# A change to a kernel

A Trainium2 kernel in raw Bass. Each change is traced through the code before it is run; then its result is given, and at the end why.

## The inputs

From the reference program:

~~~python
kernel_name = 'mk_macaron_d1_jaxref_r8_b66e17'
~~~

The reference program's inputs, by name, type and shape:

~~~text
L0_attn_x: float32 [4, 512, 128]
L0_attn_ln1_g: float32 [128]
L0_attn_ln1_b: float32 [128]
L0_attn_wq: float32 [128, 128]
L0_attn_wk: float32 [128, 128]
L0_attn_wv: float32 [128, 128]
L0_attn_wo: float32 [128, 128]
L0_attn_ln2_g: float32 [128]
L0_attn_ln2_b: float32 [128]
L0_attn_w1: float32 [128, 512]
L0_attn_w2: float32 [512, 128]
L0_ffn_router_W: float32 [128, 8]
L0_ffn_router_b: float32 [8]
L0_ffn_W1: float32 [8, 128, 512]
L0_ffn_b1: float32 [8, 512]
L0_ffn_W2: float32 [8, 512, 128]
L0_ffn_b2: float32 [8, 128]
~~~

## The kernel

This version passes the check below. Parts that the changes do not touch are left out, as marked.

~~~python
import numpy as np
import concourse.bass as bass
from concourse import mybir
from contextlib import ExitStack
P = 128
D = 128
B = 4
S = 512
TOK = B * S
T = TOK // P
GT = S // P
NG = T // GT
NE = 8
# ... lines 14 to 19 left out
NT = (TOK + NE * (P - 1)) // P
NV = NG * NE
TPE = TOK // P
TPE_BITS = TPE.bit_length() - 1
# ... lines 24 to 26 left out
PARTS = 2
NV1 = PARTS * NE
SURE = (TOK - S - NE * (P - 1) + P - 1) // P
CODES = NE * TPE + 1
ALIGNED = 32
MEAN_AT, RSTD_AT, TOK_AT, LG_AT = D, D + 1, D + 2, D + 4
PW = LG_AT + NE
# ... lines 34 to 36 left out
FIRST = 3
# ... lines 38 to 40 left out
DEEP = 4
# ... lines 42 to 48 left out
EPS = 1e-5
MAGIC = 1.5 * 2.0 ** 23
# ... lines 51 to 54 left out
def macaron_kernel(nc, x_d, g1_d, b1_d, wq_d, wk_d, wv_d, wo_d, g2_d, b2_d, w1_d, w2_d,
                   rw_d, rb_d, ew1_d, eb1_d, ew2_d, eb2_d, out_d):
    f32, bf16, f16 = mybir.dt.float32, mybir.dt.bfloat16, mybir.dt.float16
    i16, i32, u32 = mybir.dt.int16, mybir.dt.int32, mybir.dt.uint32
# ... lines 59 to 69 left out
    with ctx:
        def sb(name, shape, dt=f32):
            return ctx.enter_context(nc.sbuf_tensor(name, shape, dt))
# ... lines 73 to 82 left out
        avar = sb("avar", [P, T, 2])
        alog = sb("alog", [P, T, 2])
        aguess = sb("aguess", [P, T, 2])
        astep = sb("astep", [P, GT, 2])
# ... lines 87 to 100 left out
        ones_bf = sb("ones_bf", [P, P], bf16)
        before = sb("before", [P, P], bf16)
# ... lines 103 to 106 left out
        tileid = sb("tileid", [P, NT])
        token1 = sb("token1", [P, T])
        mhalf = sb("mhalf", [P, GT, 2])
        sel_end = sb("sel_end", [NV, NG, NE])
# ... lines 111 to 114 left out
        whole1 = sb("whole1", [1, NV1])
        ecapb = sb("ecapb", [P, GT, NE], bf16)
        ones_v = sb("ones_v", [NV, P])
# ... lines 118 to 123 left out
        oh = sb("oh", [P, T, NE], bf16)
        psum_e = sb("psum_e", [P, T])
        gate = sb("gate", [P, T])
        eid = sb("eid", [P, NT], i32)
        codei = sb("codei", [P, NT], i32)
# ... lines 129 to 133 left out
        hits = sb("hits", [P, 1])
        sums = sb("sums", [P, NG, NE])
# ... lines 136 to 145 left out
        ewc_own = sb("ewc_own", [P, UNROLL, CW])
        xT = sb("xT", [D, RING, P])
        hT = sb("hT", [P, RING, F])
        ysb = sb("ysb", [P, NT, D])
        Yg = xnT
        pay = sb("pay", [P, T, PW])
        ohsum = sb("ohsum", [P, NE], bf16)
        posu1 = sb("posu1", [P, T], u32)
# ... lines 154 to 159 stand in the diff
        h1 = sb("h1", [P, 2, GT, D])
        h1T = sb("h1T", [D, 2, S])
        eqrq = sb("eqrq", [D, 2, 2, S])
        eq, rq = eqrq[:, 0, :, :], eqrq[:, 1, :, :]
        Xp = eqrq[:, :, :, :].rearrange("p a b s -> p (a b s)")[:, 0:UNROLL * PW].rearrange("p (u w) -> p u w", w=PW)
        phiq = sb("phiq", [D, 2, S])
        ek = sb("ek", [P, 2, GT, D])
# ... lines 167 to 177 left out
        bank = [ctx.enter_context(nc.psum_tensor(f"bank{i}", [P, 512], f32)) for i in range(8)]
# ... lines 179 to 188 left out
        dve_chain = sem("dve_chain")
# ... lines 190 to 194 left out
        rstd_ready = sem("rstd_ready")
# ... lines 196 to 209 left out
        hits_ps = sem("hits_ps")
        hits_ready = sem("hits_ready")
        counts_ps = sem("counts_ps")
        tcol_ready = sem("tcol_ready")
        steps_ps = sem("steps_ps")
        inv_ready = sem("inv_ready")
        code_ps = sem("code_ps")
# ... lines 217 to 237 left out
        a_var = sem("a_var")
        a_log = sem("a_log")
        a_guess = sem("a_guess")
# ... lines 241 to 271 left out
        w2_ps = sem("w2_ps")
        x3_ready = sem("x3_ready")
# ... lines 274 to 281 left out
        list_ready = sem("list_ready")
        codes_ready = sem("codes_ready")
# ... lines 284 to 293 left out
        LN = [(kind, b) for kind in ("m0", "l", "m1") for b in range(B)]
        LN_AT = {k: i + 1 for i, k in enumerate(LN)}
# ... lines 296 to 301 left out
        def load_list(eng, table, most):
            return nc.values_load_multi_w_load_instructions(
                table, [eng.engine], min_val=0, max_val=most,
                skip_runtime_bounds_check_because="the engine that makes the table clamps all of it to this range")[1]
# ... lines 306 to 324 left out
        def ups_before_down(m, k):
            first = k + 2 if m == 0 and k > DEEP else k + 1
# ... lines 327 to 331 left out
        def row_bank(b, j):
            if b + 2 < B:
                return bank[6 + b % 2]
            return bank[((6, 7, 2, 4), (7, 6, 1, 3))[b - (B - 2)][j]]
# ... lines 336 to 339 left out
        def _(sp):
            for g in range(NG):
                sp.dma_start(x[:, g * GT:(g + 1) * GT, :], x_v[:, g, :, :]).then_inc(x_in[g], 16)
            sp.dma_start(rb[:, :], rb_d.unsqueeze(0).broadcast_to([P, NE])).then_inc(rb_in, 16)
            sp.dma_start(eb1r[:, :], eb1_d.rearrange("e (c p) -> (e c) p", p=P)).then_inc(eb_in, 16)
            sp.dma_start(ew[:, :, B2_AT:W2_AT], eb2_d.unsqueeze(0).broadcast_to([P, NE, D])).then_inc(ew_in, 16)
            sp.dma_start(ew[:, :, W1_AT:W1_AT + F], ew1_d.rearrange("e p f -> p e f")).then_inc(ew_in, 16)
            load_w2(sp, range(NE - W2_BY_ACT))
# ... lines 348 to 351 left out
            def load_weights(t, e):
                sp.dma_start(ewc[t.ahead], ew[:, bass.ds(e, 1), 0:CW].squeeze(1)).then_inc(ewc_in[t.ahead], 16)
            def store_slots(k):
                sp.dma_start(slot_scr_v[:, k, :], ysb[:, k, :]).then_inc(y_stored[group_of(k)], 16)
            sp.wait_ge(whole_ready, 1)
            codes = load_list(sp, codei[0:1, 0:NT], NE * TPE - 1)
            sp.wait_ge(ew_in, 16 * 2)
            sp.wait_ge(ebias_ready, 1)
            for k in range(NT):
                t = Tile(k)
                if k == 1:
                    sp.wait_ge(g_in[0], 16)
                if k >= FIRST:
                    sp.wait_ge(xg_T, max(1, k - LEAD))
                if k >= UNROLL:
                    sp.wait_ge(y_ready, 1 + k - UNROLL)
                    store_slots(k - UNROLL)
                load_weights(t, expert_of(codes[k]))
            for n, k in enumerate(range(NT - UNROLL, NT)):
                sp.wait_ge(y_ready, 1 + k)
                store_slots(k)
                for out, src in attention_weights[2 * n:2 * n + 2]:
                    sp.dma_start(out, src).then_inc(w_in if n < 4 else ffw_in, 16)
            sp.wait_ge(fill_ready, FILL_PARTS)
            sp.wait_ge(yb_in[NG - 1], 16 * GT)
            for at in range(0, FILL, T * D):
# ... lines 378 to 388 stand in the diff
                if k == FIRST + 1:
                    for g in range(NG):
                        sp.wait_ge(scattered[g], 16 * GT)
                    for n in range(SURE, UNROLL):
                        load_rows(sp, Tile(n), codes[n])
                if k >= UNROLL:
                    sp.wait_ge(out_done[t.ahead], 16 * t.round)
                    load_rows(sp, t, codes[k])
                    sp.wait_ge(o_ready, 1 + k - UNROLL)
                sp.wait_ge(xg_T, NT + max(1, k - LEAD))
                load_weights(t, expert_of(codes[k]))
            for u in range(UNROLL):
                sp.wait_ge(out_done[u], 16 * uses(u))
        @block.gpsimd
        def _(pool):
            chain = [0]
            def link(ins):
                chain[0] += 1
                ins.then_inc(pool_chain, 1)
                pool.wait_ge(pool_chain, chain[0])
            g = nc.gpsimd
            g.memset(ident[:, :], 0.0).then_inc(pool_chain, 1)
            g.memset(ones_bf[:, :], 1.0).then_inc(pool_chain, 1)
# ... lines 412 to 415 left out
            g.memset(sel_end[:, :, :], 1.0).then_inc(pool_chain, 1)
# ... lines 417 to 419 left out
            g.memset(add_step[:, 1:2], float(TPE)).then_inc(pool_chain, 1)
            g.memset(ones_v[:, :], 1.0).then_inc(pool_chain, 1)
            g.memset(whole[:, :], (P - 1.0) / P - 0.498046875).then_inc(pool_chain, 1)
            g.memset(whole1[:, NE:NV1], -0.498046875).then_inc(pool_chain, 1)
            g.memset(whole1[:, 0:NE], (P - 1.0) / P - 0.498046875).then_inc(pool_chain, 1)
# ... lines 425 to 451 left out
            def first_rstd(n):
# ... lines 453 to 455 left out
                g.tensor_tensor(out=rstd[:, ts, 0:1], in0=vin[:, n % 2, :, 0:1], in1=mhalf[:, :, 0:1], op=ALU.pow
                                ).then_inc(rstd_ready, 1)
            def normaliser(at):
                kind, n = LN[at]
                pool.wait_ge(stats_ready, at + 1)
                a, ts = at % 2, slice(n * GT, (n + 1) * GT)
                v = pay[:, ts, RSTD_AT:RSTD_AT + 1] if kind == "m1" else mv[:, ts, 1:2]
                g.tensor_scalar(vin[:, a, :, 0:1], v, 1.0, EPS, ALU.mult, ALU.add).then_inc(pool_chain, 1)
                chain[0] += 1
                if kind == "m1":
                    pool.wait_ge(pool_chain, chain[0])
                    g.tensor_tensor(out=v, in0=vin[:, a, :, 0:1], in1=mhalf[:, :, 0:1], op=ALU.pow).then_inc(rstd_ready, 1)
                    return
                if kind == "l":
                    g.tensor_scalar(nmean[:, a, :, :], mv[:, ts, 0:1], -1.0, None, ALU.mult).then_inc(pool_chain, 1)
                    chain[0] += 1
                    pool.wait_ge(pool_chain, chain[0])
                    link(g.tensor_tensor(out=rstd[:, ts, 0:1], in0=vin[:, a, :, 0:1], in1=mhalf[:, :, 0:1], op=ALU.pow))
                    g.tensor_tensor(out=shift[:, ts, 0:1], in0=rstd[:, ts, 0:1], in1=nmean[:, a, :, :],
                                    op=ALU.mult).then_inc(rstd_ready, 1)
                    return
                pool.wait_ge(pool_chain, chain[0])
                g.tensor_tensor(out=rstd[:, ts, 0:1], in0=vin[:, a, :, 0:1], in1=mhalf[:, :, 0:1], op=ALU.pow
                                ).then_inc(rstd_ready, 1)
# ... lines 480 to 509 left out
            g.memset(pay[:, :, TOK_AT + 1:LG_AT], 0.0).then_inc(pay_ready, 1)
# ... lines 511 to 552 left out
            def second_rows(b):
                pool.wait_ge(rstd_ready, LN_AT["l", b])
# ... lines 555 to 558 left out
                for t in range(b * GT, (b + 1) * GT):
                    last = g.tensor_scalar(h1[:, b % 2, t % GT, :], xi[:, t, :], rstd[:, t, 0:1], shift[:, t, 0:1],
                                           ALU.mult, ALU.add)
                last.then_inc(h2_by_pool, 1)
            def residuals(b):
# ... lines 564 to 567 left out
                g.tensor_tensor(out=xi[:, b * GT:(b + 1) * GT, :], in0=xi[:, b * GT:(b + 1) * GT, :],
                                in1=x[:, b * GT:(b + 1) * GT, :], op=ALU.add).then_inc(res_ready, 1)
            def scatter_rows(b, part=range(GT)):
                pool.wait_ge(pos_ready, b + 1)
                for j in part:
                    t = b * GT + j
                    g.indirect_dma_start(out=row_scr, out_offset=bass.IndirectOffsetOnAxis(ap=posu1[:, t:t + 1], axis=0),
                                         in_=pay[:, t, :], in_offset=None).then_inc(scattered[b], 16)
# ... lines 576 to 584 left out
            for b in range(B):
# ... lines 586 to 588 left out
            g.tensor_scalar(gb[:, 2:4], gb[:, 2:4], 10.0, None, ALU.mult).then_inc(gb_ready, 1)
            first_rows(2)
            g.tensor_scalar(ew[:, :, B1_AT:W2_AT], ew[:, :, B1_AT:W2_AT], 0.5, None, ALU.mult).then_inc(b2_halved, 1)
            first_rows(3)
            normaliser(LN_AT["l", 0] - 1)
            second_rows(0)
            normaliser(LN_AT["l", 1] - 1)
            residuals(0)
            normaliser(LN_AT["l", 2] - 1)
            second_rows(2)
            residuals(1)
            normaliser(LN_AT["l", 3] - 1)
            residuals(2)
# ... lines 602 to 613 stand in the diff
            A = nc.scalar.activation
            def take_xn(m, g):
                act.wait_ge(xnT_ps, m * NG + g + 1)
                A(xnT[:, g * GT:(g + 1) * GT, :], bank[xn_bank(m, g)][:, :], ACT.Copy).then_inc(xnT_ready, 1)
            def take_last_xn():
                for n, bk in enumerate((0, 4)):
                    act.wait_ge(xnT_ps, 2 * NG + n)
                    A(xnT[:, T - GT + 2 * n:T - GT + 2 * n + 2, :], bank[bk][:, 2 * n * P:(2 * n + 2) * P], ACT.Copy
                      ).then_inc(xnT_ready, 1)
            def exponentials():
                act.wait_ge(lg_ready, picks(0))
                A(ex[:, :, :], lg[:, :, :], ACT.Exp).then_inc(ex_ready, 1)
            def chances(k):
                t = Tile(k)
                act.wait_ge(xp_in[t.ahead], 16 * (1 + t.round))
                A(ex1[:, t.ahead, :], Xp[:, t.ahead, LG_AT:PW], ACT.Exp).then_inc(ex1_ready, 1)
            def experts(m):
                for k in range(NT):
# ... lines 632 to 634 left out
                    for c in range(FC):
                        if k + 1 == NT and c % 2 == 0:
                            act.wait_ge(last_ps, m * FC // 2 + 1 + c // 2)
                        last = A(hT[:, t.slot, c * P:(c + 1) * P], up_bank(k, c)[:, c * P:(c + 1) * P],
                                 ACT.Relu, scale=0.5 if m else 1.0, bias=ewc[t.ahead][:, B1_AT + c:B1_AT + c + 1])
# ... lines 640 to 646 left out
            def normal1(b, part=range(GT)):
                act.wait_ge(a_ready, b + 1)
                for j in part:
                    t = b * GT + j
                    last = A(h1[:, b % 2, j, :], x[:, t, :], ACT.Identity, scale=rstd[:, t, 1:2], bias=shift[:, t, 1:2])
                if part[-1] == (GT // 2 if b == 0 else GT) - 1:
                    last.then_inc(h1_ready, 1)
            def guess_rstd(b):
                ts = slice(b * GT, (b + 1) * GT)
                act.wait_ge(a_var, 2 * (b + 1))
# ... lines 657 to 662 stand in the diff
                    last = A(xn[:, t, :], x[:, t, :], ACT.Identity, scale=rstd[:, t, 0:1], bias=shift[:, t, 0:1])
                last.then_inc(xn_ready, 1)
            def store_xn(g):
                if g == POOL_ROWS:
                    act.wait_ge(xn_by_pool, 1)
                else:
                    act.wait_ge(xn_ready, 1 + g - (g > POOL_ROWS))
                act.dma_start(xn_scr_v[:, g, :, :], xn[:, g * GT:(g + 1) * GT, :]).then_inc(xn_stored[g], 16)
            def row_hits():
                act.wait_ge(const_ready, 12)
                act.wait_ge(rf_ready, 1)
                for n, t in enumerate(range(T - ROWS_BY_ACT, T)):
                    last = A(off_row[:, n, :], rowid[:, :], ACT.Abs, scale=-1.0, bias=rf[:, t:t + 1])
                last.then_inc(off_ready, 1)
                act.wait_ge(off_ready, 1)
                for n, t in enumerate(range(T - ROWS_BY_ACT, T)):
                    A(inr[:, t, :], off_row[:, n, :], ACT.Relu, scale=minus_token1[:, t:t + 1], bias=token1[:, t:t + 1]
                      ).then_inc(inr_by_act, 1)
            act.dma_start(rw[:, :], rw_d).then_inc(rw_in, 16)
            nc.scalar.preload_act_table_set("natural_log_exp_and_others")
# ... lines 683 to 697 left out
            def norm1(b):
                act.wait_ge(h1T_ps, b + 1)
                A(h1T[:, b % 2, :], bank[0][:, :], ACT.Identity, scale=gb[:, 0:1], bias=gb[:, 1:2]
                  ).then_inc(h1T_ready, 1)
            def attention_input(b):
                act.wait_ge(a_ready, b + 1)
                for t in range(b * GT, (b + 1) * GT):
                    last = A(xi[:, t, :], x[:, t, :], ACT.Identity, scale=rstd[:, t, 0:1], bias=shift[:, t, 0:1])
                last.then_inc(xi_ready, 1)
            def take_kv(b):
# ... lines 708 to 710 left out
                A(rk[:, s, :, :], bank[3][:, :].rearrange("p (t d) -> p t d", d=D), ACT.Relu).then_inc(k_out, 1)
                act.wait_ge(v_ps, b + 1)
                A(vx[:, s, :, 0:D], bank[4][:, :].rearrange("p (t d) -> p t d", d=D), ACT.Copy).then_inc(v_out, 1)
            def take_q(b, attention=None):
# ... lines 715 to 719 left out
                A(rq[:, s, :], bank[2][:, :], ACT.Relu).then_inc(q_out, 1)
            def normal2(b):
                act.wait_ge(rstd_ready, LN_AT["l", b])
# ... lines 723 to 731 left out
            def lookup(b, chunks=range(FC)):
                for c in chunks:
                    act.wait_ge(level_ready, b * FC + c + 1)
                    A(actT[:, b % 2, c, :], level[:, c, :], ACT.Gelu_apprx_tanh, scale=0.1).then_inc(act_ready, 1)
            def take_att(b):
                act.wait_ge(attT_ps, b + 1)
                A(attT[:, b % 2, :], bank[1][:, :], ACT.Copy).then_inc(attT_ready, 1)
# ... lines 739 to 764 left out
            normal2(3)
            lookup(1, range(2))
            norm2(2)
            lookup(1, range(2, FC))
            norm2(3)
            lookup(2, range(2))
            take_xn(1, 0)
            lookup(2, range(2, FC))
# ... lines 773 to 783 stand in the diff
                load_rows(act, Tile(k), codes[k])
            experts(1)
        @block.tensor
        def _(pe):
            mm = nc.tensor.matmul
            def keep_warm(n):
                for _ in range(n):
                    mm(bank[2][:, :], ones_bf[:, :], bc(ones_bf[:, :].unsqueeze(1), [P, 4, P]), start=True, stop=True)
            pe.wait_ge(const_ready, 2)
            keep_warm(5)
            def turn_xn(m, g):
                if m == 0:
                    pe.wait_ge(x_in[g], 16)
                else:
                    pe.wait_ge(h2T_ready, B)
                if g >= 2 - m:
                    pe.wait_ge(xnT_ready, m * NG + g - 1 + m)
                for j in range(GT):
# ... lines 802 to 804 left out
                    last = nc.tensor.transpose(bank[xn_bank(m, g)][:, j * P:(j + 1) * P],
                                               pay[:, t, 0:D] if m else x[:, t, :], ident[:, :])
                last.then_inc(xnT_ps, 1)
            def turn_last(j):
                pe.wait_ge(x3_ready, x3_count(B - 1, j))
                if j == 0:
                    pe.wait_ge(xnT_ready, 2 * NG - 1)
                turned = nc.tensor.transpose(bank[0 if j < 2 else 4][:, j * P:(j + 1) * P],
                                             pay[:, T - GT + j, 0:D], ident[:, :])
                if j % 2 == 1:
                    turned.then_inc(xnT_ps, 1)
            def logits_last(n):
                pe.wait_ge(xnT_ready, 2 * NG + n)
                if n == 0:
                    pe.wait_ge(pos_ready, NG - 1)
                for j in range(2 * n, 2 * n + 2):
                    last = mm(bank[5][:, j * NE:(j + 1) * NE], xnT[:, T - GT + j, :], rwc[:, :], start=True, stop=True)
                if n == 1:
                    last.then_inc(logits_ps, 1)
            def logits(m, g):
# ... lines 825 to 829 left out
                for j in range(GT):
                    last = mm(bank[logits_bank(m, g)][:, (at + j) * NE:(at + j + 1) * NE], xnT[:, g * GT + j, :], rwc[:, :], start=True, stop=True)
                last.then_inc(logits_ps, 1)
            def ranks():
# ... lines 834 to 836 left out
                mm(bank[5][0:NV, 0:1], whole[:, :], ones_v[0:1, 0:1], start=True, stop=False, skip_group_check=True)
                mm(bank[5][0:NV, 2:4], ident[0:NV, 0:NV], add_step[:, :], start=False, stop=False, skip_group_check=True)
                def spread(t):
                    return mm(R[:, (t + 1) * NE:T * NE], ones_bf[:, :], bc(oh[:, t, :].unsqueeze(1), [P, T - 1 - t, NE]),
                              start=False, stop=t == T - 2, skip_group_check=True)
                mm(R[:, 0:T * NE], ones_bf[0:1, :], bc(ecapb[0:1, 0, :].unsqueeze(1), [1, T, NE]),
                   start=True, stop=False, skip_group_check=True)
                mm(R[:, 0:PICKED * NE], before[:, :], oh[:, 0:PICKED, :], start=False, stop=False, skip_group_check=True)
                for t in range(PICKED):
                    spread(t)
                keep_warm(1)
                pe.wait_ge(oh_ready, picks(0))
                mm(bank[4][:, 4:5], oh[:, :, :].rearrange("p t e -> p (t e)"), ones_bf[:, 0:1], start=True, stop=True
                   ).then_inc(hits_ps, 1)
                mm(bank[6][:, 0:NT], ones_v[0:1, :], tileid[0:1, :], start=True, stop=False, skip_group_check=True)
                mm(R[:, PICKED * NE:T * NE], before[:, :], oh[:, PICKED:T, :], start=False, stop=False,
                   skip_group_check=True)
# ... lines 854 to 856 left out
                pe.wait_ge(hits_ready, 1)
                mm(bank[5][0:NV, 0:1], sums[:, :, :].rearrange("p g e -> p (g e)"), hits[:, :], start=False, stop=True,
                   skip_group_check=True).then_inc(counts_ps, 1)
# ... lines 860 to 862 left out
            def tile_list():
                pe.wait_ge(tcol_ready, 1)
                mm(bank[5][0:NV, 2:3], sel_end[:, :, :].rearrange("v g e -> v (g e)"), tcol[:, :],
                   start=False, stop=True, skip_group_check=True)
                mm(bank[5][0:NV, 3:4], sel_step[:, :, :].rearrange("v g e -> v (g e)"), tcol[:, :],
                   start=False, stop=True, skip_group_check=True).then_inc(steps_ps, 1)
                keep_warm(1)
                pe.wait_ge(inv_ready, 1)
                mm(bank[6][:, 0:NT], ones_v[0:NV - 1, :], inv[0:NV - 1, :], start=False, stop=True,
                   skip_group_check=True).then_inc(code_ps, 1)
# ... lines 873 to 878 stand in the diff
                       skip_group_check=True)
                    mm(bank[6][:, 0:NT], ones_v[0:1, :], tileid[0:1, :], start=True, stop=False, skip_group_check=True)
# ... lines 881 to 886 stand in the diff
                mm(R, ones_bf[0:1, :], ecapb[0:1, :, :], start=True, stop=False, skip_group_check=True)
                mm(R, before[:, :], oh[:, ts, :], start=False, stop=False, skip_group_check=True)
                if b >= 1:
                    pe.wait_ge(ohsum_ready, b)
                    mm(R, ones_bf[:, :], bc(ohsum[:, :].unsqueeze(1), [P, GT, NE]), start=False, stop=False,
                       skip_group_check=True)
                for j in range(GT - 1):
                    last = mm(R[:, (j + 1) * NE:GT * NE], ones_bf[:, :],
# ... lines 895 to 913 stand in the diff
                pe.wait_ge(inq_ready, 1)
                for t in range(T):
                    if t < T - ROWS_BY_ACT - ROWS_BY_POOL:
                        pe.wait_ge(inr_ready, t + 1)
                    elif t < T - ROWS_BY_ACT:
                        pe.wait_ge(inr_by_pool, t + 1 - (T - ROWS_BY_ACT - ROWS_BY_POOL))
                    else:
                        pe.wait_ge(inr_by_act, t + 1 - (T - ROWS_BY_ACT))
                    last = mm(bank[4][:, 0:NT], inr[:, t, :], inq[:, t, :], start=t == 0, stop=t == T - 1)
# ... lines 923 to 929 left out
            def experts(m, e):
# ... lines 931 to 937 left out
                def up(k):
# ... lines 939 to 941 left out
                    for c in range(FC):
                        last = mm(up_bank(k, c)[:, c * P:(c + 1) * P], ewc[t.ahead][:, c * P:(c + 1) * P],
# ... lines 944 to 973 left out
            mm(bank[4][:, 0:NE], avg[:, :], rw[:, :], start=True, stop=True).then_inc(rwmean_ps, 1)
# ... lines 975 to 1014 left out
            def queries(b):
                if b >= 1:
                    pe.wait_ge(q_out, b)
                mm(bank[2][:, :], wq[:, :], h1T[:, b % 2, :], start=True, stop=True).then_inc(q_ps, 1)
# ... lines 1019 to 1066 left out
            def down2(b):
                if b >= 2:
                    pe.wait_ge(x3_ready, x3_count(B - 2, GT - 1) if b + 1 == B else x3_count(b - 2, GT - 1))
                pe.wait_ge(act_ready, (b + 1) * FC)
                for j in range(GT):
                    if j == 1 and b >= 1:
                        logits(1, b - 1)
                    if j == GT - 1 and b >= 1:
                        ranks1(b - 1)
                        if b + 1 == B:
                            turn_last(0)
                            turn_last(1)
                    if b + 2 == B and j >= 2:
                        pe.wait_ge(level_ready, (B - 1) * FC + (1, 3)[j - 2])
                    for c in range(FC):
                        last = mm(row_bank(b, j)[:, j * P:(j + 1) * P], actT[:, b % 2, c, j * P:(j + 1) * P],
                                  w2[:, c, :], start=c == 0, stop=c == FC - 1)
                    if j + 1 == GT or b + 2 >= B:
                        last.then_inc(w2_ps, 1)
            for b in range(B):
# ... lines 1087 to 1091 left out
                else:
# ... lines 1093 to 1095 left out
                    if b + 1 < B:
# ... lines 1097 to 1101 left out
            turn_att(B - 1)
            turn2(1)
            project(B - 1)
            up2(0, range(3, FC))
            up2(1)
            turn2(2)
            down2(0)
            turn2(3)
            for b in range(1, B):
                if b + 1 < B:
# ... lines 1112 to 1130 stand in the diff
            chain = [0]
            v = nc.vector
            def link(ins):
                chain[0] += 1
                ins.then_inc(dve_chain, 1)
                dve.wait_ge(dve_chain, chain[0])
            def later(ins):
                chain[0] += 1
                ins.then_inc(dve_chain, 1)
                return chain[0]
            def statistics(kind, n, src, at=mv):
                for j in range(GT):
                    last = v.bn_stats(stat[:, j, :], src[:, n * GT + j, :])
                link(last)
# ... lines 1145 to 1147 left out
                dve.wait_ge(stats_ready, LN_AT[kind, n])
            def pick(m, g, n=1):
                ts, nt = slice(g * GT, (g + n) * GT), n * GT
                lg_at = pay[:, ts, LG_AT:PW] if m else lg[:, ts, :]
                scale = pay[:, ts, RSTD_AT:RSTD_AT + 1] if m else rstd[:, ts, 0:1]
                dve.wait_ge(logits_ps, m * NG + g + n)
                dve.wait_ge(rstd_ready, LN_AT[f"m{m}", g + n - 1])
                link(v.tensor_tensor(out=lg_at,
                                     in0=bank[logits_bank(m, g)][:, 0:nt * NE].rearrange("p (t e) -> p t e", e=NE),
                                     in1=bc(scale, [P, nt, NE]), op=ALU.mult))
                link(v.tensor_tensor(out=lg_at, in0=lg_at,
                                     in1=bc(rb[:, :].unsqueeze(1), [P, nt, NE]), op=ALU.add))
                link(v.tensor_reduce(lmax[:, ts], lg_at, AX, ALU.max))
                v.tensor_tensor(out=lg_at, in0=lg_at, in1=bc(lmax[:, ts].unsqueeze(2), [P, nt, NE]),
                                op=ALU.subtract).then_inc(lg_ready, 1)
# ... lines 1163 to 1165 left out
                link(v.scalar_tensor_tensor(out=key[:, ts, :], in0=lg_at, scalar=0.0,
                                            in1=bc(prefer[:, :].unsqueeze(1), [P, nt, NE]),
                                            op0=ALU.is_ge, op1=ALU.mult))
                link(v.tensor_reduce(kmax[:, ts], key[:, ts, :], AX, ALU.max))
                v.tensor_tensor(out=oh[:, ts, :], in0=key[:, ts, :], in1=bc(kmax[:, ts].unsqueeze(2), [P, nt, NE]),
# ... lines 1171 to 1176 left out
            def row_hits(tiles):
                for t in tiles:
                    v.tensor_scalar(inr[:, t, :], rowid[:, :], rf[:, t:t + 1], token1[:, t:t + 1],
                                    ALU.is_equal, ALU.mult).then_inc(inr_ready, 1)
            def first_shift(g):
                ts = slice(g * GT, (g + 1) * GT)
                dve.wait_ge(rstd_ready, g + 1)
                v.scalar_tensor_tensor(out=shift[:, ts, 0:1], in0=rstd[:, ts, 0:1], scalar=-1.0, in1=mv[:, ts, 0:1],
                                       op0=ALU.mult, op1=ALU.mult).then_inc(shift_ready, 1)
            def list_sources():
                dve.wait_ge(src_ps, 1)
                v.tensor_scalar(srcu[:, :], bank[4][:, 0:NT], 1.0, 0.0, ALU.subtract, ALU.max).then_inc(src_ready, 1)
            def route():
                dve.wait_ge(oh_ready, picks(0))
                dve.wait_ge(const_ready, 11)
                dve.wait_ge(hits_ps, 1)
                v.tensor_copy(hits[:, :], bank[4][:, 4:5]).then_inc(hits_ready, 1)
                dve.wait_ge(counts_ps, 1)
                v.tensor_scalar(tcol[:, :], bank[5][0:NV, 0:1], MAGIC, MAGIC, ALU.add, ALU.subtract).then_inc(tcol_ready, 1)
                dve.wait_ge(rank_ps, 1)
                R = bank[3]
                link(v.tensor_tensor(out=v3[:, :, :], in0=R[:, 0:T * NE].rearrange("p (t e) -> p t e", e=NE),
                                     in1=oh[:, :, :], op=ALU.mult))
                pos_done = later(v.tensor_reduce(pos[:, :], v3[:, :, :], AX, ALU.add))
                dve.wait_ge(steps_ps, 1)
                v.tensor_scalar(inv[:, :], tileid[0:NV, :], bank[5][0:NV, 2:3], bank[5][0:NV, 3:4], ALU.is_ge, ALU.mult
                                ).then_inc(inv_ready, 1)
                dve.wait_ge(dve_chain, pos_done)
                link(v.tensor_scalar(qf[:, :], pos[:, :], 1.0 / P, -0.498046875, ALU.mult, ALU.add))
                qf_done = later(v.tensor_scalar(qf[:, :], qf[:, :], MAGIC, MAGIC, ALU.add, ALU.subtract))
                dve.wait_ge(dve_chain, qf_done)
                v.scalar_tensor_tensor(out=rf[:, :], in0=qf[:, :], scalar=-float(P), in1=pos[:, :],
                                       op0=ALU.mult, op1=ALU.add).then_inc(rf_ready, 1)
                dve.wait_ge(rf_ready, 1)
                row_hits(range(2))
                dve.wait_ge(code_ps, 1)
                v.tensor_scalar(codei[:, :], bank[6][:, 0:NT], NE * TPE - 1.0, None, ALU.min).then_inc(whole_ready, 1)
                dve.wait_ge(whole_ready, 1)
                v.tensor_scalar(eid[:, :], codei[:, :], TPE_BITS, None, ALU.arith_shift_right).then_inc(eid_ready, 1)
# ... lines 1216 to 1219 left out
                link(v.tensor_tensor(out=kq[:, :, :], in0=inq[:, :, :], in1=bc(tileid[:, :].unsqueeze(1), [P, T, NT]),
                                     op=ALU.mult))
                link(v.tensor_reduce(ktok[:, :], kq[:, :, :], AX, ALU.add))
                v.scalar_tensor_tensor(out=posu[:, :], in0=ktok[:, :], scalar=float(P), in1=rf[:, :],
                                       op0=ALU.mult, op1=ALU.add).then_inc(posu_ready, 1)
                gates()
            def place(b):
                ts = slice(b * GT, (b + 1) * GT)
                R = bank[5][:, GT * NE:2 * GT * NE].rearrange("p (t e) -> p t e", e=NE)
                dve.wait_ge(rank1_ps, b + 1)
                link(v.tensor_tensor(out=v3[:, ts, :], in0=R, in1=oh[:, ts, :], op=ALU.mult))
                with nc.allow_low_precision(reason="a sum of one whole number below 2 to the 14 and zeros"):
                    v.tensor_reduce(posu1[:, ts], v3[:, ts, :], AX, ALU.add).then_inc(pos_ready, 1)
                if b + 1 < NG:
                    with nc.allow_low_precision(reason="sums of up to 16 ones"):
# ... lines 1235 to 1251 stand in the diff
                    t = Tile(k)
                    dve.wait_ge(xg_T, m * NT + 1 + t.k)
                    v.tensor_copy(xT[:, t.slot, :], bank[t.parity][:, 0:P]).then_inc(xT_ready, 1)
                def take_y(k):
                    t = Tile(k)
                    dve.wait_ge(y_ps, m * NT + 1 + t.k)
                    if m == 0:
                        v.tensor_tensor(out=ysb[:, t.k, :], in0=bank[4 + t.parity][:, 0:D],
                                        in1=ewc[t.ahead][:, B2_AT:W2_AT], op=ALU.add).then_inc(y_ready, 1)
                    else:
                        dve.wait_ge(dve_chain, rest_done[k])
                        v.scalar_tensor_tensor(out=ysb[:, k, :], in0=bank[4 + t.parity][:, 0:D],
                                               scalar=gate1[:, k:k + 1], in1=ysb[:, k, :], op0=ALU.mult, op1=ALU.add
                                               ).then_inc(o_ready, 1)
                def normal(k):
# ... lines 1267 to 1270 left out
                    v.tensor_scalar(Xg[:, t.ahead, :], Xp[:, t.ahead, 0:D], Xp[:, t.ahead, MEAN_AT:MEAN_AT + 1],
                                    Xp[:, t.ahead, RSTD_AT:RSTD_AT + 1], ALU.subtract, ALU.mult).then_inc(xg_ready, 1)
                rest_done = {}
                def rest_of_rows(k):
                    t = Tile(k)
                    dve.wait_ge(ex1_ready, k + 1)
                    link(v.tensor_reduce(sum1[:, k:k + 1], ex1[:, t.ahead, :], AX, ALU.add))
                    link(v.reciprocal(gate1[:, k:k + 1], sum1[:, k:k + 1]))
                    rest_done[k] = later(v.scalar_tensor_tensor(
                        out=ysb[:, k, :], in0=ewc[t.ahead][:, B2_AT:W2_AT], scalar=gate1[:, k:k + 1],
                        in1=Xp[:, t.ahead, 0:D], op0=ALU.mult, op1=ALU.add))
# ... lines 1282 to 1315 left out
            def first_variances(b):
# ... lines 1317 to 1320 left out
                v.tensor_scalar(avar[:, ts, 0:1], mv[:, ts, 1:2], 1.0, EPS, ALU.mult, ALU.add).then_inc(a_var, 1)
                v.tensor_scalar(avar[:, ts, 1:2], mv[:, ts, 1:2], 1.0 + EPS, EPS * EPS, ALU.mult, ALU.add).then_inc(a_var, 1)
# ... lines 1323 to 1327 left out
            def finish_rstd(b):
                ts = slice(b * GT, (b + 1) * GT)
                dve.wait_ge(a_guess, b + 1)
# ... lines 1331 to 1335 left out
                v.scalar_tensor_tensor(out=shift[:, ts, :], in0=rstd[:, ts, :], scalar=-1.0,
                                       in1=bc(mv[:, ts, 0:1], [P, GT, 2]), op0=ALU.mult, op1=ALU.mult).then_inc(a_ready, 1)
# ... lines 1338 to 1356 left out
            v.tensor_scalar(sums[:, :, :], sums[:, :, :], 1.0 / P, None, ALU.mult).then_inc(sums_ready, 1)
# ... lines 1358 to 1360 left out
            v.tensor_tensor(out=rwc[:, :], in0=rw[:, :], in1=bank[4][:, 0:NE], op=ALU.subtract).then_inc(rwc_ready, 1)
# ... lines 1362 to 1375 left out
            def phi(dst, e, r, done):
                v.scalar_tensor_tensor(out=dst, in0=e, scalar=1.0, in1=r, op0=ALU.min, op1=ALU.add).then_inc(done, 1)
# ... lines 1378 to 1466 left out
            for b in range(B - 2):
# ... lines 1468 to 1473 left out
                v.tensor_tensor(out=pay[:, b * GT:(b + 1) * GT, 0:D],
                                in0=bank[6 + b % 2][:, :].rearrange("p (t d) -> p t d", d=D),
                                in1=xi[:, b * GT:(b + 1) * GT, :], op=ALU.add).then_inc(x3_ready, 1)
                dve.wait_ge(x3_ready, b + 1)
                statistics("m1", b, pay[:, :, 0:D], pay[:, :, MEAN_AT:RSTD_AT + 1])
            def row_tile(b, j):
                t = b * GT + j
                dve.wait_ge(w2_ps, x3_count(b, j))
                v.tensor_tensor(out=pay[:, t, 0:D], in0=row_bank(b, j)[:, j * P:(j + 1) * P], in1=xi[:, t, :], op=ALU.add
                                ).then_inc(x3_ready, 1)
                dve.wait_ge(x3_ready, x3_count(b, j))
                return later(v.bn_stats(stat[:, j, :], pay[:, t, 0:D]))
            def row_statistics(b, stats_done):
                dve.wait_ge(dve_chain, stats_done)
                for j in range(GT):
                    last = v.bn_aggr(pay[:, b * GT + j, MEAN_AT:RSTD_AT + 1], stat[:, j, :])
                last.then_inc(stats_ready, 1)
                dve.wait_ge(stats_ready, LN_AT["m1", b])
            quantise(B - 1)
            dve.wait_ge(res_ready, B - 1)
            row_tile(B - 2, 0)
            pick(1, NG - 3)
            row_tile(B - 2, 1)
# ... lines 1497 to 1509 stand in the diff
            list_tiles()
            experts(1)
_INS = ['L0_attn_x', 'L0_attn_ln1_g', 'L0_attn_ln1_b', 'L0_attn_wq', 'L0_attn_wk', 'L0_attn_wv', 'L0_attn_wo',
        'L0_attn_ln2_g', 'L0_attn_ln2_b', 'L0_attn_w1', 'L0_attn_w2', 'L0_ffn_router_W', 'L0_ffn_router_b',
        'L0_ffn_W1', 'L0_ffn_b1', 'L0_ffn_W2', 'L0_ffn_b2']
_OUTS = [((B, S, D), 'float32')]
def kernel(**inputs):
# ... lines 1517 to 1533 left out
~~~

## The check

Each version is built for the chip and then run in the instruction-level simulator with its race detector on. The run must end, and the outputs must be finite and agree with the reference within bounds. A version can fail by a data race, a semaphore race, a deadlock, NaN or inf, wrong values, a read of memory that it has not written, or a refusal by the build. The simulator fills memory that was never written with NaN and refuses most reads of bytes that still belong to an earlier tile.

## Change 1, to the kernel above

~~~diff
--- before.py
+++ after.py
@@ -154,6 +154,11 @@
         tcol1 = sb("tcol1", [NV1, 1])
         inv1 = sb("inv1", [NV1, NT])
         lists = sb("lists", [P, 2, ALIGNED], i32)
+        first_lists = sb("first_lists", [P, 2, ALIGNED], i32)
+        hits_a = sb("hits_a", [P, 1])
+        tcol_a = sb("tcol_a", [NE, 1])
+        step_a = sb("step_a", [NE, 1])
+        inv_a = sb("inv_a", [NE, SURE])
         ex1 = sb("ex1", [P, UNROLL, NE])
         sum1 = sb("sum1", [P, NT])
         gate1 = sb("gate1", [P, NT])
@@ -378,11 +383,11 @@
                 n = min(T * D, FILL - at)
                 sp.dma_start(row_fill_v[:, at:at + n], xn[:, :, :].rearrange("p t d -> p (t d)")[:, 0:n]).then_inc(fill_done, 16)
             sp.wait_ge(list_ready, 1)
-            first = load_list(sp, lists[0:1, 1, 0:FIRST], NE - 1)
+            first = load_list(sp, first_lists[0:1, 1, 0:FIRST], NE - 1)
             sp.wait_ge(b2_halved, 1)
             for k in range(FIRST):
                 load_weights(Tile(k), first[k])
-            sp.wait_ge(codes_ready, 1)
+            sp.wait_ge(codes_ready, 2)
             codes = load_list(sp, lists[0:1, 0, 0:NT], CODES - 1)
             for k in range(FIRST, NT):
                 t = Tile(k)
@@ -602,12 +607,11 @@
             normaliser(LN_AT["m1", 0] - 1)
             residuals(B - 1)
             pool.wait_ge(fill_done, 16 * len(range(0, FILL, T * D)))
+            scatter_rows(0, range(GT // 2))
+            normaliser(LN_AT["m1", 1] - 1)
+            scatter_rows(0, range(GT // 2, GT))
             for b in range(1, B):
-                ahead_of = GT // 2 if b + 1 < B else 1
-                scatter_rows(b - 1, range(ahead_of))
-                normaliser(LN_AT["m1", b] - 1)
-                scatter_rows(b - 1, range(ahead_of, GT))
-            scatter_rows(B - 1)
+                scatter_rows(b)
             store_rows()
         @block.scalar
         def _(act):
@@ -657,6 +661,12 @@
                 A(alog[:, ts, :], avar[:, ts, :], ACT.Ln).then_inc(a_log, 1)
                 act.wait_ge(a_log, b + 1)
                 A(aguess[:, ts, :], alog[:, ts, :], ACT.Exp, scale=-0.5).then_inc(a_guess, 1)
+            def guess_last(b):
+                ts = slice(b * GT, (b + 1) * GT)
+                act.wait_ge(a_var, 2 * B + 1 + b - (B - 2))
+                A(alog[:, ts, 0:1], avar[:, ts, 0:1], ACT.Ln).then_inc(a_log, 1)
+                act.wait_ge(a_log, B + 1 + b - (B - 2))
+                A(aguess[:, ts, 0:1], alog[:, ts, 0:1], ACT.Exp, scale=-0.5).then_inc(a_guess, 1)
             def renormalise(g):
                 act.wait_ge(shift_ready, g + 1)
                 for t in range(g * GT, (g + 1) * GT):
@@ -773,11 +783,13 @@
             lookup(3, range(2))
             take_xn(1, 1)
             lookup(3, range(2, FC))
+            nc.scalar.preload_act_table_set("natural_log_exp_and_others")
             take_xn(1, 2)
+            guess_last(B - 2)
             take_last_xn()
-            nc.scalar.preload_act_table(ACT.Exp)
+            guess_last(B - 1)
             act.wait_ge(codes_ready, 1)
-            codes = load_list(act, lists[0:1, 0, 0:SURE], CODES - 1)
+            codes = load_list(act, first_lists[0:1, 0, 0:SURE], CODES - 1)
             for g in range(NG - 1):
                 act.wait_ge(scattered[g], 16 * GT)
             for k in range(SURE):
@@ -873,6 +885,9 @@
             def ranks1(b):
                 ts = slice(b * GT, (b + 1) * GT)
                 R = bank[5][:, GT * NE:2 * GT * NE]
+                if b == NG - 2:
+                    mm(bank[7][:, 8:8 + SURE], ones_v[0:1, :], tileid[0:1, 0:SURE], start=True, stop=False, skip_group_check=True)
+                    mm(bank[7][0:NE, 2:3], whole1[:, NE:NV1], ones_v[0:1, 0:1], start=False, stop=False, skip_group_check=True)
                 if b == NG - 1:
                     mm(bank[4][0:NV1, 0:1], whole1[:, :], ones_v[0:1, 0:1], start=True, stop=False, skip_group_check=True)
                     mm(bank[4][0:NV1, 2:4], ident[0:NV1, 0:NV1], add_step[0:NV1, :], start=False, stop=False,
@@ -881,6 +896,9 @@
                 pe.wait_ge(oh_ready, picks(1, b))
                 if b == 0:
                     pe.wait_ge(pay_ready, 2)
+                if b == NG - 2:
+                    mm(bank[7][0:(b + 1) * GT * NE, 0:1], oh[:, 0:(b + 1) * GT, :].rearrange("p t e -> p (t e)"),
+                       ones_bf[:, 0:1], start=False, stop=True, skip_group_check=True).then_inc(hits_ps, 1)
                 if b == NG - 1:
                     mm(bank[6][:, NT:NT + 1], oh[:, :, :].rearrange("p t e -> p (t e)"), ones_bf[:, 0:1],
                        start=False, stop=True, skip_group_check=True).then_inc(hits_ps, 1)
@@ -895,19 +913,32 @@
                               bc(oh[:, b * GT + j, :].unsqueeze(1), [P, GT - 1 - j, NE]),
                               start=False, stop=j == GT - 2, skip_group_check=True)
                 last.then_inc(rank1_ps, 1)
+            def first_counts():
+                rows = (NG - 1) * GT * NE
+                pe.wait_ge(hits_ready, 2)
+                mm(bank[7][0:NE, 2:3], sums[0:rows, 1, :], hits_a[0:rows, :], start=False, stop=True, skip_group_check=True
+                   ).then_inc(counts_ps, 1)
+            def first_ends():
+                pe.wait_ge(tcol_ready, 2)
+                mm(bank[7][0:NE, 4:5], sel_end[0:NE, NG - 1, :], tcol_a[:, :], start=False, stop=True, skip_group_check=True
+                   ).then_inc(steps_ps, 1)
+            def first_codes():
+                pe.wait_ge(inv_ready, 2)
+                mm(bank[7][:, 8:8 + SURE], ones_v[0:NE, :], inv_a[:, :], start=False, stop=True, skip_group_check=True
+                   ).then_inc(code_ps, 1)
             def tile_list1():
                 first = NG - PARTS
-                pe.wait_ge(hits_ready, 2)
+                pe.wait_ge(hits_ready, 3)
                 mm(bank[4][0:NV1, 0:1], sums[:, 0:PARTS, :].rearrange("p g e -> p (g e)"), hits[:, :],
                    start=False, stop=True, skip_group_check=True).then_inc(counts_ps, 1)
                 keep_warm(2)
-                pe.wait_ge(tcol_ready, 2)
+                pe.wait_ge(tcol_ready, 3)
                 mm(bank[4][0:NV1, 2:3], sel_end[0:NV1, first:NG, :].rearrange("v g e -> v (g e)"), tcol1[:, :],
                    start=False, stop=True, skip_group_check=True)
                 mm(bank[4][0:NV1, 3:4], sel_step[0:NV1, first:NG, :].rearrange("v g e -> v (g e)"), tcol1[:, :],
                    start=False, stop=True, skip_group_check=True).then_inc(steps_ps, 1)
                 keep_warm(2)
-                pe.wait_ge(inv_ready, 2)
+                pe.wait_ge(inv_ready, 3)
                 mm(bank[6][:, 0:NT], ones_v[0:NV1 - 1, :], inv1[0:NV1 - 1, :], start=False, stop=True,
                    skip_group_check=True).then_inc(code_ps, 1)
             def sources():
@@ -1112,19 +1143,23 @@
                     up2(b + 1)
                 turn_xn(1, b - 1)
                 down2(b)
+            first_counts()
             turn_last(2)
             logits_last(0)
-            keep_warm(1)
+            first_ends()
             turn_last(3)
+            keep_warm(3)
+            first_codes()
+            logits_last(1)
+            keep_warm(2)
+            pe.wait_ge(list_ready, 1)
+            e = load_list(pe, first_lists[0:1, 1, 0:SURE], NE - 1)
             keep_warm(4)
-            logits_last(1)
-            keep_warm(8)
             ranks1(NG - 1)
             tile_list1()
-            keep_warm(10)
-            pe.wait_ge(list_ready, 1)
-            e = load_list(pe, lists[0:1, 1, 0:NT], NE - 1)
-            keep_warm(9)
+            keep_warm(3)
+            pe.wait_ge(list_ready, 2)
+            e = e + load_list(pe, lists[0:1, 1, 0:NT - SURE], NE - 1)
             experts(1, e)
         @block.vector
         def _(dve):
@@ -1235,17 +1270,51 @@
                         v.tensor_reduce(ohsum[:, :], oh[:, 0:(b + 1) * GT, :].rearrange("p t e -> p e t"), AX, ALU.add
                                         ).then_inc(ohsum_ready, 1)
             def take_hits():
+                dve.wait_ge(hits_ps, 3)
+                v.tensor_copy(hits[:, :], bank[6][:, NT:NT + 1]).then_inc(hits_ready, 1)
+            def first_hits():
+                rows = (NG - 1) * GT * NE
                 dve.wait_ge(hits_ps, 2)
-                v.tensor_copy(hits[:, :], bank[6][:, NT:NT + 1]).then_inc(hits_ready, 1)
+                v.tensor_copy(hits_a[0:rows, :], bank[7][0:rows, 0:1]).then_inc(hits_ready, 1)
+            def first_tiles():
+                dve.wait_ge(counts_ps, 2)
+                v.tensor_scalar(tcol_a[:, :], bank[7][0:NE, 2:3], MAGIC, MAGIC, ALU.add, ALU.subtract).then_inc(tcol_ready, 1)
+                dve.wait_ge(tcol_ready, 2)
+                return later(v.tensor_scalar(step_a[:, :], tcol_a[:, :], -1.0, float(TPE), ALU.mult, ALU.add))
+            def first_steps(step_done):
+                dve.wait_ge(dve_chain, step_done)
+                dve.wait_ge(steps_ps, 2)
+                v.tensor_scalar(inv_a[:, :], tileid[0:NE, 0:SURE], bank[7][0:NE, 4:5], step_a[:, 0:1], ALU.is_ge, ALU.mult
+                                ).then_inc(inv_ready, 1)
+            def first_list():
+                dve.wait_ge(code_ps, 2)
+                v.tensor_scalar(first_lists[:, 0, 0:SURE], bank[7][:, 8:8 + SURE], NE * TPE - 1.0, None, ALU.min
+                                ).then_inc(codes_ready, 1)
+                dve.wait_ge(codes_ready, 1)
+                v.tensor_scalar(first_lists[:, 1, 0:SURE], first_lists[:, 0, 0:SURE], TPE_BITS, None, ALU.arith_shift_right
+                                ).then_inc(list_ready, 1)
+            def variances(b):
+                ts = slice(b * GT, (b + 1) * GT)
+                v.tensor_scalar(avar[:, ts, 0:1], pay[:, ts, RSTD_AT:RSTD_AT + 1], 1.0, EPS, ALU.mult, ALU.add
+                                ).then_inc(a_var, 1)
+            def deviations(b):
+                ts = slice(b * GT, (b + 1) * GT)
+                dve.wait_ge(a_guess, B + 1 + b - (B - 2))
+                link(v.scalar_tensor_tensor(out=astep[:, :, 0:1], in0=aguess[:, ts, 0:1], scalar=-0.5, in1=aguess[:, ts, 0:1],
+                                            op0=ALU.mult, op1=ALU.mult))
+                link(v.tensor_tensor(out=astep[:, :, 0:1], in0=astep[:, :, 0:1], in1=avar[:, ts, 0:1], op=ALU.mult))
+                v.scalar_tensor_tensor(out=pay[:, ts, RSTD_AT:RSTD_AT + 1], in0=astep[:, :, 0:1], scalar=1.5,
+                                       in1=aguess[:, ts, 0:1], op0=ALU.add, op1=ALU.mult).then_inc(rstd_ready, 1)
             def list_tiles():
-                dve.wait_ge(counts_ps, 2)
+                dve.wait_ge(counts_ps, 3)
                 v.tensor_scalar(tcol1[:, :], bank[4][0:NV1, 0:1], MAGIC, MAGIC, ALU.add, ALU.subtract).then_inc(tcol_ready, 1)
-                dve.wait_ge(steps_ps, 2)
+                dve.wait_ge(steps_ps, 3)
                 v.tensor_scalar(inv1[:, :], tileid[0:NV1, :], bank[4][0:NV1, 2:3], bank[4][0:NV1, 3:4], ALU.is_ge, ALU.mult
                                 ).then_inc(inv_ready, 1)
-                dve.wait_ge(code_ps, 2)
+                dve.wait_ge(code_ps, 3)
                 link(v.tensor_scalar(codei[:, :], bank[6][:, 0:NT], NE * TPE - 1.0, None, ALU.min))
-                v.tensor_scalar(lists[:, 1, 0:NT], codei[:, :], TPE_BITS, None, ALU.arith_shift_right).then_inc(list_ready, 1)
+                v.tensor_scalar(lists[:, 1, 0:NT - SURE], codei[:, SURE:NT], TPE_BITS, None, ALU.arith_shift_right
+                                ).then_inc(list_ready, 1)
                 v.tensor_scalar(lists[:, 0, 0:NT], bank[6][:, 0:NT], CODES - 1.0, None, ALU.min).then_inc(codes_ready, 1)
             def experts(m):
                 def take_x(k):
@@ -1497,13 +1566,21 @@
             row_tile(B - 2, 2)
             place(NG - 3)
             row_statistics(B - 2, row_tile(B - 2, 3))
+            variances(B - 2)
             dve.wait_ge(res_ready, B)
             row_tile(B - 1, 0)
+            deviations(B - 2)
             pick(1, NG - 2)
             row_tile(B - 1, 1)
+            first_hits()
             place(NG - 2)
             row_tile(B - 1, 2)
+            step_done = first_tiles()
             row_statistics(B - 1, row_tile(B - 1, 3))
+            variances(B - 1)
+            first_steps(step_done)
+            first_list()
+            deviations(B - 1)
             pick(1, NG - 1)
             take_hits()
             place(NG - 1)
~~~

### Trace

1. The hunks in order.
 - Buffers: first_lists [P,2,32] i32, hits_a, tcol_a, step_a, inv_a [8,SURE].
 - SP: first expert ids come from first_lists, and codes_ready rises to 2.
 - Pool: normaliser stays for m1 groups 0 and 1 only, and the scatters are regrouped.
 - ACT: guess_last on avar, alog, aguess; table preload moved; SURE codes from first_lists.
 - PE ranks1(2): two seeds and a hit count in bank 7 (columns 8.., 2 and 0).
 - PE: first_counts, first_ends, first_codes in bank 7 columns 2, 4, 8..; later counts move from 2 to 3.
 - PE tail: reordered, with ids loaded in two parts.
 - DVE: first_hits, first_tiles, first_steps, first_list, variances, deviations; list_tiles writes ids from SURE on.
 - DVE tail: the new calls are interleaved.

2. Constants. T = 16, GT = 4, NG = 4, NE = 8. NT = (2048 + 1016)//128 = 23 and TPE = 16. SURE = (2048 - 512 - 1016 + 127)//128 = 5. The early product fills bank 7 columns 8:13. The id parts are 5 and 18, together 23. `lists[:, 1, 0:NT - SURE]` takes `codei[:, SURE:NT]`, 18 columns on each side.

3. Does the Pool lose an increment of rstd_ready? LN_AT of ("m1", 0..3) is 9, 10, 11, 12. The Pool supplies 9 and 10. `deviations(2)` and `deviations(3)` supply 11 and 12. The DVE runs `pick(1, NG - 3)`, which waits for 10, before deviations(2), so the 11th cannot overtake the 10th. No mixed count results.

4. The variance data. row_statistics ends with a wait on stats_ready, so `variances(b)` reads finished variances. Four first_variances calls bring a_var to 8, and guess_last waits for 9 and 10. a_guess waits are 5 and 6. deviations waits for ACT before reading aguess, and the ACT wait on a_var also covers avar. pick waits for rstd_ready before it scales. scatter_rows waits for pos_ready, later on the DVE. With g = v^-1/2, the result is g(1.5 - 0.5 g²v), one Newton step on the right value.

5. Can the new waits form a cycle? deviations(2) needs guess_last(2), behind take_xn(1,2), which needs turn_xn(1,2). The PE issues that before down2(3). first_hits needs hits_ps 2, from ranks1(2) after pick(1,2). first_counts needs hits_ready 2. first_tiles needs counts_ps 2, issued before turn_last(2). first_steps needs steps_ps 2; first_ends comes after logits_last(0), which needs pos_ready 3 from place(2), already earlier on the DVE. first_list needs code_ps 2, from first_codes after turn_last(3). Every link points backwards, so the printed lines show no deadlock.

6. Accumulation bits in bank 7. `mm(bank[7][:, 8:8 + SURE], ... start=True ...)` clears the bank in all four quadrants, as the Trainium skill's PSUM page says, and sets columns 8:13. The whole1 seed with start=False overwrites column 2. The hit count on 96 partitions overwrites column 0. Column 2 then accumulates, column 4 overwrites, and columns 8:13 accumulate on tileid. The arithmetic is sound if nobody else needs the bank.

7. Who else uses bank 7 at that time? `row_bank` for b = 3 gives `(7, 6, 1, 3)[j]`. down2(3) with j = 0 writes `bank[7][:, 0:128]` and increments w2_ps. The DVE reads it in row_tile(3,0): `in0=row_bank(b, j)[:, j * P:(j + 1) * P]`, columns 0:128, which include 2 and 8:13. The question is whether the seeds in ranks1(2) come after that read.

8. Walk the PE through down2(3).
 - Entry: `pe.wait_ge(x3_ready, x3_count(B - 2, GT - 1))` covers row (2,3) only. Then act_ready 16, from ACT.
 - j = 0: four matmuls into bank 7.
 - j = 1: logits(1,2), then four into bank 6.
 - j = 2: four into bank 1; the level_ready wait is only for b = 2.
 - j = 3: ranks1(2). Its first instructions are the two bank 7 matmuls. Only afterwards comes `pe.wait_ge(oh_ready, picks(1, b))`.
 - turn_last(0), which waits for x3_count(3,0), follows ranks1(2).

9. Does the oh_ready wait help? oh for group 2 is made by pick(1,2), and the DVE runs row_tile(3,0) before it. So the hit matmul, after the wait, is ordered behind the read. The two seeds are in front of it and are not. The printed lines leave no gap between the head of ranks1 and that wait.

10. The left-out lines. Lines 825 to 829 in logits may hold waits. logits(1,2) needs xnT of group 2, copied by ACT, and bank 5 free of earlier readers, meaning pick(1,1) and place(1). All of these precede row_tile(3,0) on the DVE. No printed wait there names x3_ready for row (3,0).

11. How likely is the overlap? The DVE may still wait at `dve.wait_ge(res_ready, B)` or be in variances(2) and row statistics, while the PE needs only twelve matmuls and the logits to reach the seeds. The start=True seed can then replace row (3,0) columns 8:13 and the whole1 seed column 2, giving wrong x3 values. If the read is running, TensorE and VectorE meet in one bank and quadrant, which the Trainium skill's PSUM page calls PSUM_COLLISION. Either way the accesses are unordered. The old seeds of banks 4 and 6 in ranks1(3) stand after turn_last(3), which has waited for every row.

12. Remaining places. SP reads first_lists after list_ready 1, and its write there waits for codes_ready 1. ACT reads codes at codes_ready 1. SP takes the full codes at 2. PE loads the rest at list_ready 2. hits_a rows 0:96, tcol_a, step_a (wait on step_done) and inv_a are each written before their readers. Each new DVE instruction takes at most one PSUM tensor input, with PSUM pointer scalars allowed. The lines that fill `sums` and sel_end are left out.

13. Weighing. Counts, list lengths and the rstd handover hold up. The bank 7 seeds precede the printed waits that order the PE behind the DVE read of row (3,0). A hidden wait in logits is the only escape. The forecast is a data race on bank 7, met before any comparison of values.

Verdict before the run: it fails with a data race (chance of passing: 14 in 100).

### Result

The version failed with a data race.

~~~text
PsumBankConflict: PSUM bank conflict (core 0): PE WRITE(bank7) and the earlier DVE READ(bank7) both use PSUM bank 7, partitions 0-31, and nothing orders them: the earlier instruction is DVE instruction #348 and engine PE is only synchronized with DVE instructions through #341.
Prior Instruction I-5087 : DVE TensorTensor wait:S[w2_ps]>=7 out=[dt.float32@pay_set+1680:[[2240, 128], [1, 128]]] in=[dt.float32@bank7_set:[[512, 128], [1, 128]], dt.float32@xi_set+1536:[[2048, 128], [1, 128]]] op=AluOpType.add  update:S[x3_ready]++1
Current Instruction I-3458 :  PE Matmult out=[dt.float32@bank7_set+8:[[512, 128], [1, 5]]] in=[dt.float32@tileid_set:[[23, 1], [1, 5]], dt.float32@ones_v_set:[[128, 1], [1, 128]]] start_tensor_calc=True stop_tensor_calc=False tile_size=(32, 128) tile_position=(0, 0) 
~~~

## Trying a fix

Steps 8 and 9 found this: the PE Matmult at `bank7_set+8` is the five-column seed in `ranks1(2)`, and DVE #348 (`w2_ps>=7`) is row (3,0)'s read, beyond #341. A repair can supply a wait on that read's `x3_ready` increment before the first seed.

~~~diff
--- before.py
+++ after.py
@@ -887,4 +887,5 @@
                 R = bank[5][:, GT * NE:2 * GT * NE]
                 if b == NG - 2:
+                    pe.wait_ge(x3_ready, x3_count(B - 1, 0))
                     mm(bank[7][:, 8:8 + SURE], ones_v[0:1, :], tileid[0:1, 0:SURE], start=True, stop=False, skip_group_check=True)
                     mm(bank[7][0:NE, 2:3], whole1[:, NE:NV1], ones_v[0:1, 0:1], start=False, stop=False, skip_group_check=True)
~~~

The read itself increments `x3_ready`, so both seeds now follow it. No new cycle is visible: row (3,0) needs only the j = 0 product of `down2(3)`, already issued, and the next PE wait, for `oh_ready`, already depends on a later DVE step. Later bank 7 products each wait for the DVE reader before them. The main risk is a second fault in the early list arithmetic, since the left-out lines fill `sums` and `sel_end`. Chance of passing: 82 in 100.

The patched version passed the check.

The run confirms that the `x3_ready` wait orders both seeds behind row (3,0)'s read, and that the early list then gives right values; the patched version was not run on a chip. The patch cures the fault, giving up only the chance for the seeds to issue before that read. In the forecast, "needs only the j = 0 product" is false: `dve.wait_ge(res_ready, B)` also stands before `row_tile(B - 1, 0)`.

## Why change 1 failed

The rule that decides the case is in the message and in the PSUM page of the Trainium skill: two engines on one bank and quadrant have to be ordered, whichever columns they touch. The seeds read only constants, so no data dependence brought a wait with it. Before the change `ranks1` wrote nothing to bank 7, so the read of row (3,0) there had no such rival.

A chip could be harmed, depending on timing (not run): a collision error and bad data, or row values overwritten before the read.

The trace in hindsight. Steps 7 to 9 decided it. Steps 7 and 9 hold; step 8 has one false phrase, "covers row (2,3) only": with row (3,0) at count 7, as the message shows, the count there is 6, which covers batches 0 and 1 and all four rows of batch 2. The conclusion stands. Step 8's "act_ready 16" and "four matmuls" and step 11's "twelve matmuls" take FC as 4, which is not printed. Step 10 is wrong that the copy of `xnT` precedes row (3,0)'s read on the DVE: the copy runs on ACT, and no printed wait puts it before that read. Step 10 also left open a hidden wait in `logits`; the message, with PE synchronized only through #341, settles that none covers the read. The overwrite in step 11 is possible but was not seen. Step 12 left the early list's arithmetic partly to left-out lines; the patched version's pass bears it out for the checked inputs.

To carry over. When a change adds accesses to a PSUM bank, list what other engines last read or wrote in the same bank and quadrants, and check that those accesses are ordered before the first new one, here the seed, and not merely before the matmul that adds to it.
